# A change to a kernel

A Trainium2 kernel in raw Bass. Each change is traced through the code before it is run; then its result is given, and at the end why.

## The inputs

The reference program's inputs, by name, type and shape:

~~~text
x: float32 [16, 128, 128]
ctx_1024: float32 [16, 128, 128]
L0_xattn_Wq: float32 [128, 128]
L0_xattn_bq: float32 [128]
L0_xattn_Wk: float32 [128, 128]
L0_xattn_bk: float32 [128]
L0_xattn_Wv: float32 [128, 128]
L0_xattn_bv: float32 [128]
L0_xattn_Wo: float32 [128, 128]
L0_xattn_bo: float32 [128]
L0_ffn_Wqkv: float32 [6, 128, 3072]
L0_ffn_q_scale: float32 [6, 64]
L0_ffn_k_scale: float32 [6, 64]
L0_ffn_Wo: float32 [6, 1024, 128]
L0_ffn_ln_g: float32 [6, 128]
L0_ffn_ln_b: float32 [6, 128]
L0_ffn_W1: float32 [6, 128, 682]
L0_ffn_b1: float32 [6, 682]
L0_ffn_W2: float32 [6, 341, 128]
L0_ffn_b2: float32 [6, 128]
L1_xattn_Wq_c: float32 [128, 128]
L1_xattn_bq_c: float32 [128]
L1_xattn_Wk_s: float32 [128, 128]
L1_xattn_bk_s: float32 [128]
L1_xattn_Wv_s: float32 [128, 128]
L1_xattn_bv_s: float32 [128]
L1_xattn_Wq_s: float32 [128, 128]
L1_xattn_bq_s: float32 [128]
L1_xattn_Wk_c: float32 [128, 128]
L1_xattn_bk_c: float32 [128]
L1_xattn_Wv_c: float32 [128, 128]
L1_xattn_bv_c: float32 [128]
L1_xattn_Wg: float32 [128, 256]
L1_xattn_bg: float32 [128]
L1_ffn_wqkv: float32 [2, 128, 1536]
L1_ffn_q_scale: float32 [2, 64]
L1_ffn_k_scale: float32 [2, 64]
L1_ffn_wo: float32 [2, 512, 128]
L1_ffn_ln_g: float32 [2, 128]
L1_ffn_ln_b: float32 [2, 128]
L1_ffn_w1: float32 [2, 128, 682]
L1_ffn_b1: float32 [2, 682]
L1_ffn_w2: float32 [2, 341, 128]
L1_ffn_b2: float32 [2, 128]
~~~

## The kernel

This version passes the check below. Parts that the changes do not touch are left out, as marked.

~~~python
from contextlib import ExitStack
import numpy as np
import concourse.bass as bass
from concourse import mybir
ALU = mybir.AluOpType
ACT = mybir.ActivationFunctionType
F32 = mybir.dt.float32
I32 = mybir.dt.int32
BF16 = mybir.dt.bfloat16
AX = mybir.AxisListType
P = 128
NB = 16
# ... lines 13 to 47 left out
def build(nc, A, out):
# ... lines 49 to 56 left out
    with ExitStack() as ctx:
        sb = lambda name, shape, dt=F32: ctx.enter_context(nc.sbuf_tensor(name, shape, dt))
        sem = lambda name: ctx.enter_context(nc.semaphore(name))
        bank = [ctx.enter_context(nc.psum_tensor(f"bank{i}", [P, BLK], F32)) for i in range(8)]
# ... lines 61 to 149 left out
        ln_rsqrt = sem("ln_rsqrt")
# ... lines 151 to 250 left out
        def g_broadcast(pe, n, k, o):
            pe.wait_ge(ln_rsqrt, (n + 3) * RSQ)
            pe_broadcast(k, o)
# ... lines 254 to 262 left out
        def g_normalise(dve, n, k, o):
            dve.wait_ge(LN["bc"], NBLK + n + 1)
            nc.vector.tensor_tensor(group(z, k), g_cen[n % 2], bank[o][:], ALU.mult).then_inc(LN["xn"], 1)
# ... lines 266 to 463 left out
        def _(pe):
# ... lines 465 to 526 left out
            def x_step(s):
# ... lines 528 to 538 left out
                if s == 8:
                    pe.wait_ge(X0["res"], s - 2)
                    g_broadcast(pe, 0, 0, 7)
# ... lines 542 to 565 left out
            def pe_phase(ph):
# ... lines 567 to 714 left out
                def group_norm(s, slot_):
# ... lines 716 to 722 left out
                    if s % 2 == 0 and slot_ == 0:
                        normal_free(s)
                        g_broadcast(pe, n, n, 2)
# ... lines 726 to 743 left out
                def group_norm_1(s, slot_):
# ... lines 745 to 751 left out
                    if slot_ == 3:
                        g_broadcast(pe, n, n - 8, 2)
# ... lines 754 to 771 left out
                def step_0(s):
# ... lines 773 to 830 left out
                    if s == hi + 1:
                        for k in range(2):
                            g_broadcast(pe, 4 + k, k, k)
# ... lines 834 to 1041 left out
                                          start=True, stop=True)
                mm.then_inc(FF["var"], 1)
            def half_broadcast(h, o):
                pe.wait_ge(FF["rstd"], RSQ * (32 + h))
                for j in range(2):
                    mm = nc.tensor.transpose(bank4[o][:, j, :], fy[3][:, 2 * h + j:2 * h + j + 1].to_broadcast([P, P]), ident[:])
                mm.then_inc(FF["bc"], 1)
            def half_in(h, part, c, o):
                at_, w = CH[c]
                pe.wait_ge(FF["aff"], 32 + h)
                off = HID * (1 - part) + at_
                nc.tensor.matmul(bank[o][0:w, 0:256], w1[1][:, off:off + w], half(fxn, h), start=True, stop=True).then_inc(FF["up"], 1)
            def half_down(h, o):
                for c in range(3):
                    w = CH[c][1]
                    pe.wait_ge(FF["hid"], 3 * (31 + h) + c + 1)
                    mm = nc.tensor.matmul(bank[o][:, 0:256], w2[1][0:w, c, :], half(hid[c], h)[0:w, :], start=c == 0, stop=c == 2)
                mm.then_inc(FF["y"], 1)
            def full_in(part, c, o):
                at_, w = CH[c]
                pe.wait_ge(FF["aff"], 31)
                off = HID * (1 - part) + at_
                nc.tensor.matmul(bank[o][0:w, :], w1[1][:, off:off + w], fxn, start=True, stop=True).then_inc(FF["up"], 1)
            def full_down(o):
                for c in range(3):
                    w = CH[c][1]
                    pe.wait_ge(FF["hid"], 3 * 30 + c + 1)
                    mm = nc.tensor.matmul(bank[o][:], w2[1][0:w, c, :], hid[c][0:w, :], start=c == 0, stop=c == 2)
                mm.then_inc(FF["y"], 1)
            def tail(project_out):
                full_in(0, 1, 3)
                full_in(0, 2, 4)
                pe.wait_ge(AT["oe"][1], 112)
                project_out(111, (0,), 0)
                pe.wait_ge(in_act, NBLK + 2)
                half_mean(0, 1)
                pe.wait_ge(AT["res"][0], nth(0, 111))
                project_out(111, (1,), 1)
                full_in(1, 0, 5)
                full_in(1, 1, 6)
                pe.wait_ge(FF["ge"], 3 * 30 + 1)
                full_in(1, 2, 2)
                half_var(0, 1)
                pe.wait_ge(AT["res"][1], nth(1, 111))
                half_mean(1, 7)
                half_broadcast(0, 1)
                full_down(3)
                half_in(0, 0, 0, 1)
                half_in(0, 0, 1, 4)
                half_in(0, 0, 2, 0)
                half_var(1, 7)
                half_in(0, 1, 0, 5)
                half_in(0, 1, 1, 6)
                half_in(0, 1, 2, 2)
                half_broadcast(1, 7)
                turn_back(2, 3)
                half_down(0, 1)
                half_in(1, 0, 0, 7)
                half_in(1, 0, 1, 4)
                half_in(1, 0, 2, 0)
                half_in(1, 1, 0, 5)
                half_in(1, 1, 1, 6)
                half_in(1, 1, 2, 2)
                half_back(0, 1)
                pe.wait_ge(in_act, NBLK + 3)
                half_down(1, 3)
                half_back(1, 7)
            t0, ff0 = pe_phase(PHASES[0])
            t1, project_out = pe_phase(PHASES[1])
            def between(s, part):
                if (s, part) == (1, 1):
                    ff0(99, 0)
                    ff0(99, 1)
                if (s, part) == (1, 2):
                    ff0(99, 2)
                if (s, part) == (2, 1):
                    ff0(100, 0)
                    pe.wait_ge(FF["outer"], 3)
                    g_mean(pe, 6, 2, 6)
                if (s, part) == (2, 2):
# ... lines 1122 to 1128 stand in the diff
                if s == 4:
                    ff0(102, part)
                if (s, part) == (5, 0):
                    ff0(103, 1)
                if (s, part) == (5, 1):
                    pe.wait_ge(FF["outer"], 4)
                    g_mean(pe, 7, 3, 2)
                if (s, part) == (5, 2):
                    g_var(pe, 7, 3, 2)
                if (s, part) == (6, 1):
                    g_broadcast(pe, 7, 3, 2)
                if s in (7, 9):
                    n = 8 + (s - 7) // 2
                    if part == 0:
                        pe.wait_ge(LN["xn"], NBLK + n)
                        pe.wait_ge(YP["gt"], 8 * (n - 7))
# ... lines 1145 to 1157 stand in the diff
                    y_gate(fourth)
                between(s, 1)
                if third >= 0:
                    y_probs(third)
                if second >= 0:
                    y_values_in(second)
                if new >= 0:
                    y_first_projections(new)
                if third >= 0:
                    y_outputs(third)
                between(s, 2)
            turn_tokens(0)
            turn_tokens(1)
            pe.wait_ge(c_pool, 1)
            first_mean(0, 4)
            pe.wait_ge(ld_xw, 8 * 16)
            x_keys(0, 5)
            x_values_in(0, 6)
            first_mean(1, 7)
            pe_var(pe, 0, 1, 4)
            turn_tokens(2)
            pe.wait_ge(XP["dve"], K_READY[0])
            x_keys(1, 5)
            pe.wait_ge(XP["act"], V_READY[0])
            x_values_in(1, 6)
            turn_tokens(3)
            first_broadcast(0, 4)
            first_mean(2, 0)
            first_mean(3, 2)
            pe.wait_ge(in_act, 3)
            x_queries(0, 1)
            pe_var(pe, 1, 4, 7)
            x_step(0)
            pe.wait_ge(LN["xn"], 1)
            first_broadcast(1, 4)
            pe.wait_ge(XP["dve"], K_READY[1])
            first_broadcast(2, 5)
            pe.wait_ge(XP["act"], V_READY[1])
            first_broadcast(3, 6)
            x_queries(1, 7)
            pe.wait_ge(LN["xn"], 2)
            x_keys(2, 4)
            pe.wait_ge(LN["xn"], 3)
            x_values_in(2, 5)
            pe.wait_ge(LN["xn"], 4)
            x_queries(2, 6)
            pe.wait_ge(XP["dve"], K_READY[2])
            pe.wait_ge(XP["act"], V_READY[2])
            x_step(1)
            pe.wait_ge(XP["act"], Q_READY[1])
            x_keys(3, 7)
            pe.wait_ge(XP["act"], Q_READY[2])
            x_values_in(3, 6)
            pe.wait_ge(XP["dve"], K_READY[3])
            x_queries(3, 7)
            pe.wait_ge(XP["act"], Q_READY[3])
            nc.tensor.matmul(bank[7][:, 256:257], xwo[:], xbv[:], start=True, stop=True).then_inc(X0["y"], 1)
            for s in range(2, NB + 1):
                x_step(s)
            pe.wait_ge(XP["act"], MASKS_READY)
            for s in range(98):
                t0(s)
            y_step(0)
            t0(98)
            for s in range(1, 10):
                y_step(s)
            t1(96)
            y_step(10)
            y_step(11)
            for s in range(97, 112 + 2):
                t1(s)
                if s >= 112:
                    turn_back(s - 112, s - 112)
            tail(project_out)
        @block.scalar
        def _(act):
            col = lambda a: a.rearrange("(p o) -> p o", o=1)
            for i, n in enumerate(("Wq", "Wk", "Wv")):
                act.dma_start(xw[:, i, :], A["L0_xattn_" + n]).then_inc(ld_xw, 16)
            for i, n in enumerate(("bq", "bk", "bo")):
# ... lines 1238 to 1717 left out
        def _(dve):
# ... lines 1719 to 1746 left out
            def x_step(s):
# ... lines 1748 to 1756 left out
                if s == 8:
                    g_normalise(dve, 0, 0, 7)
# ... lines 1759 to 1777 left out
            def dve_phase(ph):
# ... lines 1779 to 1910 left out
                def group_norm(s, slot_):
# ... lines 1912 to 1916 left out
                    if s % 2 == 0 and slot_ == 0:
                        g_normalise(dve, n, n, 2)
# ... lines 1919 to 1936 left out
                def group_norm_1(s, slot_):
# ... lines 1938 to 1942 left out
                    if slot_ == 3:
                        g_normalise(dve, n, n - 8, 2)
# ... lines 1945 to 1962 left out
                def step_0(s):
# ... lines 1964 to 1990 left out
                    if s == hi + 1:
                        for k in range(2):
                            g_normalise(dve, 4 + k, k, k)
# ... lines 1994 to 2150 left out
            def half_hidden(h, c, o):
                w, f = CH[c][1], 31 + h
                dve.wait_ge(FF["up"], 6 * f + c + 4)
                dve.wait_ge(FF["gelu"], 3 * f + c + 1)
                dve.wait_ge(FF["y"], 31)
                nc.vector.scalar_tensor_tensor(out=half(hid[c], h)[0:w, :], in0=bank[o][0:w, 0:256], scalar=b1[1][0:w, c:c + 1],
                                               in1=half(gl[c], h)[0:w, :], op0=ALU.add, op1=ALU.mult).then_inc(FF["hid"], 1)
            def full_hidden(c, o):
                w = CH[c][1]
                dve.wait_ge(FF["up"], 6 * 30 + c + 4)
                dve.wait_ge(FF["gelu"], 3 * 30 + c + 1)
                nc.vector.scalar_tensor_tensor(out=hid[c][0:w, :], in0=bank[o][0:w, :], scalar=b1[1][0:w, c:c + 1],
                                               in1=gl[c][0:w, :], op0=ALU.add, op1=ALU.mult).then_inc(FF["hid"], 1)
            def full_close(o):
                dve.wait_ge(FF["y"], 31)
                x = group(z, 2)
                nc.vector.scalar_tensor_tensor(out=x, in0=bank[o][:], scalar=lnp[1][:, 2:3], in1=x, op0=ALU.add, op1=ALU.add
                                               ).then_inc(FF["z"], 1)
            def half_close(h, o):
                dve.wait_ge(FF["y"], 32 + h)
                x = half(group(z, 3), h)
                nc.vector.scalar_tensor_tensor(out=x, in0=bank[o][:, 0:256], scalar=lnp[1][:, 2:3], in1=x, op0=ALU.add, op1=ALU.add
                                               ).then_inc(FF["z"], 1)
            def half_outer(h):
                dve.wait_ge(FF["z"], 32 + h)
                x = half(group(base_x, 3), h)
                nc.vector.tensor_tensor(x, x, half(group(z, 3), h), ALU.add).then_inc(FF["outer"], 1)
            def tail(residual):
                residual(0, 111)
                half_centre(0, 1)
                residual(1, 111)
                for c, o in ((0, 5), (1, 6), (2, 2)):
                    full_hidden(c, o)
                half_newton(0, 1)
                half_centre(1, 7)
                half_normalise(0, 1)
                full_close(3)
                outer(PHASES[1], 2)
                half_newton(1, 7)
                for c, o in ((0, 5), (1, 6), (2, 2)):
                    half_hidden(0, c, o)
                half_normalise(1, 7)
                half_close(0, 1)
                half_outer(0)
                for c, o in ((0, 5), (1, 6), (2, 2)):
                    half_hidden(1, c, o)
                half_close(1, 3)
                half_outer(1)
            def between(s, part):
                if (s, part) == (1, 1):
                    ff0(99, 0)
                    ff0(99, 1)
                    outer(PHASES[0], 2)
                if (s, part) == (1, 2):
                    ff0(99, 2)
                if (s, part) == (2, 1):
                    ff0(100, 0)
                    g_centre(dve, 6, 2, 6)
                if (s, part) == (2, 2):
                    g_newton(dve, 6, 2, 6)
                    ff0(100, 2)
                if (s, part) == (3, 0):
                    g_normalise(dve, 6, 2, 6)
                    ff0(101, 0)
                if (s, part) == (3, 1):
                    ff0(101, 1)
                if s == 4:
                    ff0(102, part)
                if (s, part) == (5, 0):
                    ff0(103, 1)
                    outer(PHASES[0], 3)
                if (s, part) == (5, 1):
                    g_centre(dve, 7, 3, 2)
                if (s, part) == (5, 2):
                    g_newton(dve, 7, 3, 2)
                if (s, part) == (6, 1):
                    g_normalise(dve, 7, 3, 2)
                if s in (7, 9):
                    n = 8 + (s - 7) // 2
                    if part == 0:
# ... lines 2231 to 2238 stand in the diff
                if second >= 0:
                    y_row_max(second)
                if new >= 0:
                    y_project(new, 0)
                if second >= 0:
                    y_subtract(second)
                if fourth >= 0:
                    y_gate(fourth, 0)
                between(s, 1)
                if new >= 0:
                    y_project(new, 1)
                if fourth >= 0:
                    y_gate(fourth, 1)
                if second >= 0:
                    y_row_sum(second)
                if fourth >= 0:
                    y_gate(fourth, 2)
                if second >= 0:
                    y_inverse(second)
                if fourth >= 0:
                    y_gate(fourth, 3)
                between(s, 2)
            for s in range(98):
                t0(s)
            y_step(0)
            t0(98)
            for s in range(1, 10):
                y_step(s)
            t1(96)
            y_step(10)
            y_step(11)
            for s in range(97, 112 + 2):
                t1(s)
                if s in (111, 113):
                    outer(PHASES[1], (s - 111) // 2)
            tail(residual)
_INS = ["x", "ctx_1024"] + ["L0_xattn_" + n for n in "Wq bq Wk bk Wv bv Wo bo".split()] \
    + ["L0_ffn_" + n for n in "Wqkv q_scale k_scale Wo ln_g ln_b W1 b1 W2 b2".split()] \
    + ["L1_xattn_" + n for n in "Wq_c bq_c Wk_s bk_s Wv_s bv_s Wq_s bq_s Wk_c bk_c Wv_c bv_c Wg bg".split()] \
    + ["L1_ffn_" + n for n in "wqkv q_scale k_scale wo ln_g ln_b w1 b1 w2 b2".split()]
def kernel(**inputs):
    import concourse.bacc as _bacc
    from concourse.bass_utils import run_bass_kernel_spmd as _run
    nc = _bacc.Bacc("TRN2", target_bir_lowering=False, num_devices=1)
    arrays, aps = {}, {}
    for name in _INS:
        a = np.ascontiguousarray(inputs[name])
        arrays[f"in_{name}_dram"] = a
        aps[name] = nc.dram_tensor(f"in_{name}_dram", a.shape, mybir.dt.from_np(a.dtype), kind="ExternalInput").ap()
    out = nc.dram_tensor("out_0_dram", (NB, P, P), F32, kind="ExternalOutput").ap()
    build(nc, aps, out)
    r = _run(nc, [arrays], core_ids=[0])
    return r.results[0]["out_0_dram"]
~~~

## The check

Each version is built for the chip and then run in the instruction-level simulator with its race detector on. The run must end, and the outputs must be finite and agree with the reference within bounds. A version can fail by a data race, a semaphore race, a deadlock, NaN or inf, wrong values, a read of memory that it has not written, or a refusal by the build. The simulator fills memory that was never written with NaN and refuses most reads of bytes that still belong to an earlier tile.

## Change 1, to the kernel above

~~~diff
--- before.py
+++ after.py
@@ -1122,7 +1122,6 @@
                     g_var(pe, 6, 2, 6)
                     ff0(100, 2)
                 if (s, part) == (3, 0):
-                    g_broadcast(pe, 6, 2, 6)
                     ff0(101, 0)
                 if (s, part) == (3, 1):
                     ff0(101, 1)
@@ -1145,13 +1144,16 @@
                         g_mean(pe, n, n - 8, 2)
                     if part == 1:
                         g_var(pe, n, n - 8, 2)
-                    if part == 2:
-                        g_broadcast(pe, n, n - 8, 2)
+                if (s, part) in ((8, 0), (9, 2)):
+                    n = 8 + (s - 8) // 2
+                    g_broadcast(pe, n, n - 8, 2)
             def y_step(s):
                 new, second, third, fourth = (y_pair(s - d) for d in range(4))
                 between(s, 0)
                 if new >= 0:
                     y_second_projections(new)
+                if s == 3:
+                    g_broadcast(pe, 6, 2, 6)
                 if second >= 0:
                     y_scores(second)
                 if fourth >= 0:
@@ -2231,8 +2233,9 @@
                         g_centre(dve, n, n - 8, 2)
                     if part == 1:
                         g_newton(dve, n, n - 8, 2)
-                    if part == 2:
-                        g_normalise(dve, n, n - 8, 2)
+                if (s, part) in ((8, 0), (9, 2)):
+                    n = 8 + (s - 8) // 2
+                    g_normalise(dve, n, n - 8, 2)
             def y_step(s):
                 new, second, third, fourth = (y_pair(s - d) for d in range(4))
                 between(s, 0)
~~~

### Trace

1. Hunks, in order.
 - PE `between`, (3, 0): `g_broadcast(pe, 6, 2, 6)` leaves its place ahead of `ff0(101, 0)`. It touches bank 6, `ln_rsqrt` and `LN["bc"]`.
 - PE `between`, s in (7, 9): the part 2 broadcast goes. A new branch for (8, 0) and (9, 2) computes `n = 8 + (s - 8) // 2` and broadcasts into bank 2.
 - PE `y_step`: at s == 3 the group 6 broadcast now follows `y_second_projections(new)`.
 - DVE `between`: `g_normalise` gets the same new branch and formula, reading bank 2 and `g_cen[n % 2]` and writing `group(z, n - 8)`.

2. Group 6: can the later broadcast close a cycle? DVE at (3, 0) still runs `g_normalise(dve, 6, 2, 6)` first, which waits `LN["bc"]` >= NBLK + 7. PE now runs `ff0(101, 0)` and `y_second_projections` before supplying that count. A cycle needs one of those two to wait on the normalise itself or on DVE work issued after it, such as DVE's own `ff0(101, 0)` or `y_project(new, 0)`. The bodies of `ff0` and `y_second_projections` are left out, as is whether the latter writes bank 6. The printed lines show no such wait. This place stays possible but unproved.

3. Group 8, trip (8, 0): n = 8 + 0 // 2 = 8. PE waits `ln_rsqrt` >= 11 * RSQ, which the mean, variance and Newton steps of s = 7 lead to. It then broadcasts k = 0 into bank 2. DVE waits `LN["bc"]` >= NBLK + 9 and multiplies `g_cen[0]` by bank 2 into `group(z, 0)`, raising `LN["xn"]`. At (9, 0) PE waits `LN["xn"]` >= NBLK + 9 before the next mean reuses bank 2. DVE has issued this normalise before reaching s = 9, so that wait can be met. The delayed trip for group 8 closes on these counts.

4. Trip (9, 2): what is n? The old formula gave 8 + (9 - 7) // 2 = 9. The new one gives 8 + (9 - 8) // 2 = 8 + 1 // 2 = 8. Mean, variance, centre and Newton in the s in (7, 9) branch still use 8 + 2 // 2 = 9. The statistics therefore belong to group 9, while the broadcast and normalise at (9, 2) name group 8, k = 0.

5. PE side of (9, 2): `pe.wait_ge(ln_rsqrt, (n + 3) * RSQ)` asks for 11 * RSQ instead of 12 * RSQ. That was already reached for the trip in step 3, so it holds back nothing. The broadcast into bank 2 is no longer tied to completion of Newton for group 9. Intermediate PE work such as `y_outputs` might delay it through other semaphores, but those bodies are left out.

6. DVE side of (9, 2): `dve.wait_ge(LN["bc"], NBLK + n + 1)` asks for NBLK + 9 instead of NBLK + 10. The broadcast at (8, 0) already supplied it, and DVE itself passed the same wait at (8, 0). The wait therefore orders nothing against the second broadcast. DVE reads all of `bank[2]` with `tensor_tensor` while PE may be about to write it, may be writing it, or may have just finished. No other wait stands between these calls in the printed lines. The Trainium skill's page on PSUM says a TensorE write and a VectorE access to one bank and quadrant at the same time collide with no arbitration, so a semaphore must separate them. Here none does.

7. Does the miscount also hang? The second broadcast and normalise still run, and `g_normalise` still raises `LN["xn"]` by 1. Assuming the hidden `pe_broadcast` raises `LN["bc"]` on each call, the later counts for n = 10 and up still add up. No deadlock follows from the formula.

8. Values: `group(z, 0)` is rewritten from `g_cen[0]` and an unordered bank 2, while `group(z, 1)` never receives its normalised group 9. Wrong values would follow even under a lucky order. That fault would be seen at the output comparison, after the race on bank 2.

9. Weighing: the unordered pair on bank 2 at (9, 2) is present on every schedule, because the wait is stale by construction. The wrong result for group 9 is also certain but is met later. A cycle at s = 3 would come earlier, yet it rests on unseen waits. The forecast is a data race: PE's broadcast write against DVE's normalise read of bank 2.

Verdict before the run: it fails with a data race (chance of passing: 2 in 100).

### Result

The version failed with a data race.

~~~text
PsumBankConflict: PSUM bank conflict (core 0): PE WRITE(bank2) and the earlier DVE READ(bank2) both use PSUM bank 2, partitions 0-31, and nothing orders them: the earlier instruction is DVE instruction #4137 and engine PE is only synchronized with DVE instructions through #4134.
Prior Instruction I-49426 : DVE TensorScalarPtr wait:S[ln_var]>=12 out=[dt.float32@lt_s_set+4:[[16, 128], [1, 4]]] in=[dt.float32@bank2_set:[[512, 128], [2, 4]], 0.00001] op0=AluOpType.add reverse0=False op1=AluOpType.bypass reverse1=False apply_transpose=False is_tensor_scalar_addr=False is_scalar_tensor_tensor=False is_tensor_tensor_scan=False negate_second_output=False  update:S[ln_rsqrt]++1
Current Instruction I-25174 :  PE Matmult wait:S[ln_rsqrt]>=121 out=[dt.float32@bank2_set:[[512, 128], [1, 128]]] in=[dt.float32@ident_set:[[128, 128], [1, 128]], dt.float32@rstd_set:[[16, 128], [0, 128]]] start_tensor_calc=True stop_tensor_calc=True is_transpose=True tile_size=(128, 128) tile_position=(0, 0) 
~~~

## Trying a fix

Steps 4 and 5 found it. The Matmult's `ln_rsqrt` >= 121 is 11 * RSQ with RSQ = 11, group 8's count; the DVE read waiting `ln_var` >= 12 is likely group 9's Newton on bank 2. Both engines need n = 9 at (9, 2), so n = s.

~~~diff
--- before.py
+++ after.py
@@ -1146,5 +1146,5 @@
                         g_var(pe, n, n - 8, 2)
                 if (s, part) in ((8, 0), (9, 2)):
-                    n = 8 + (s - 8) // 2
+                    n = s
                     g_broadcast(pe, n, n - 8, 2)
             def y_step(s):
@@ -2235,5 +2235,5 @@
                         g_newton(dve, n, n - 8, 2)
                 if (s, part) in ((8, 0), (9, 2)):
-                    n = 8 + (s - 8) // 2
+                    n = s
                     g_normalise(dve, n, n - 8, 2)
             def y_step(s):
~~~

At (9, 2) PE now waits `ln_rsqrt` >= 132, after Newton for group 9, and DVE waits `LN["bc"]` >= NBLK + 10; (8, 0) keeps n = 8. No count of increments changes. The failed run reached the trip at s = 9, so the moved group 6 broadcast closed no cycle at s = 3. A wrong value from a hidden use of bank 6 remains a small risk, so passing is likely. Chance of passing: 91 in 100.

The patched version passed the check.

The run confirms that n = 9 at (9, 2) removes the race, and that the moved group 6 broadcast brings neither deadlock nor wrong values in the simulator; the patched version was not run on a chip. The patch cures the fault, adds no order beyond group 9's own counts and keeps the change's new places. No run tested either hunk alone. That the DVE read belongs to Newton remains a guess at left-out lines, marked likely.

## Why change 1 failed

The deciding rule is the checker's: two engines' accesses to one bank and quadrant need an order between them. The Trainium skill's PSUM page agrees that a semaphore must guard them.

Before the change, mean, Newton, broadcast and normalise of groups 8 and 9 all took n from `8 + (s - 7) // 2`, so each wait asked for its own group's count. A chip would be harmed: even without a collision, group 9 is never normalised.

The trace in hindsight. The forecast of a data race was right. Step 4 decided it, by computing n = 8 at (9, 2), and step 5 named the lost tie to Newton. Step 9 is false where it names the pair "PE's broadcast write against DVE's normalise read of bank 2": the message names an earlier DVE read, the one that raises `ln_rsqrt`. The normalise read of step 6 is likely unordered too, but no run reported it. Step 2 rested on left-out bodies; the patched version keeps the broadcast at s == 3 and passes, so that doubt is settled for the check.

To carry over. When a step is moved to other loop trips and its index formula is rewritten, evaluate the formula at every new trip and compare it with the index its producers use; an index that comes out too low also lowers every semaphore threshold that grows with it.
